# A change to a kernel

A Trainium2 kernel in Tile for eight cores. Each change is traced through the code before it is run; then its result is given, and at the end why.

## The inputs

From the reference program:

~~~python
kernel_name = 'mk_prb_d1_jaxref_r8_7fb352'
~~~

The reference program's inputs, by name, type and shape, before any split over the cores:

~~~text
L0_attn_x: bfloat16 [4, 1024, 128]
L0_attn_ln1_w: bfloat16 [128]
L0_attn_ln1_b: bfloat16 [128]
L0_attn_wqkv_w: bfloat16 [128, 384]
L0_attn_wg_w: bfloat16 [128, 128]
L0_attn_wo_w: bfloat16 [128, 128]
L0_attn_gn_w: bfloat16 [2]
L0_attn_gn_b: bfloat16 [2]
L0_attn_ln2_w: bfloat16 [128]
L0_attn_ln2_b: bfloat16 [128]
L0_attn_w1_w: bfloat16 [128, 128]
L0_attn_w1_b: bfloat16 [128]
L0_attn_w2_w: bfloat16 [128, 128]
L0_attn_w2_b: bfloat16 [128]
L0_ffn_Wfc_s: bfloat16 [128, 512]
L0_ffn_bfc_s: bfloat16 [512]
L0_ffn_Wproj_s: bfloat16 [512, 128]
L0_ffn_bproj_s: bfloat16 [128]
L0_ffn_Wr: bfloat16 [128, 8]
L0_ffn_Wfc: bfloat16 [8, 128, 512]
L0_ffn_bfc: bfloat16 [8, 512]
L0_ffn_Wproj: bfloat16 [8, 512, 128]
L0_ffn_bproj: bfloat16 [8, 128]
~~~

## The kernel

This version passes the check below. Lines that stand in the diff are not repeated here, as marked.

~~~python
import numpy as np
import concourse.bass as bass
import concourse.tile as tile
from concourse import mybir
from concourse.libnrt import (
    PhysicalAddress,
    get_dma_mask_from_physical,
    logical_to_physical_core_id,
)
BF = mybir.dt.bfloat16
F32 = mybir.dt.float32
ALU = mybir.AluOpType
ACTF = mybir.ActivationFunctionType
P = 128
S = 1024
HALF = 512
NJ = 4
HD = 64
ROT = 32
EPS = 1e-5
NE = 8
def input_shard_spec():
    return {"L0_attn_x": (("core_a", "core_b"), "hbm", None)}
def _bf16(a):
    import ml_dtypes
    return np.ascontiguousarray(np.asarray(a, np.float32).astype(ml_dtypes.bfloat16))
def _tables():
    half = np.arange(0, ROT, 2, dtype=np.float64)
    inv = 1.0 / 10000.0 ** (half / ROT)
    t = np.arange(S, dtype=np.float64)
    fr = np.repeat(t[:, None] * inv, 2, axis=-1)
    sv = (half + 0.4 * ROT) / (1.4 * ROT)
    sc = sv[None, :] ** (((t - S // 2) / 512.0)[:, None])
    sc = np.concatenate([sc, sc], -1)
    cos, sin = np.cos(fr), np.sin(fr)
    sgn = np.where(np.arange(ROT) % 2 == 0, -1.0, 1.0)
    tab = np.zeros((2, P, 4, HALF), np.float64)
    for h in range(2):
        g = 1.0 - 2.0 ** (-5.0 - h)
        for w, (scale, dec) in enumerate(
            ((sc, g ** (t - HALF)), (1.0 / sc, g ** (HALF - t)))
        ):
            C = np.ones((S, HD))
            Sn = np.zeros((S, HD))
            C[:, :ROT] = cos * scale
            Sn[:, :ROT] = sin * scale * sgn
            C *= dec[:, None]
            Sn *= dec[:, None]
            for c in range(2):
                r = slice(c * HALF, (c + 1) * HALF)
                tab[c, h * HD : (h + 1) * HD, 2 * w] = C[r].T
                tab[c, h * HD : (h + 1) * HD, 2 * w + 1] = Sn[r].T
    bd = np.zeros((2, P, P))
    bd[1, :HD, :HD] = 1.0
    bd[1, HD:, HD:] = 1.0
# ... lines 56 to 62 stand in the diff
    x = ins["L0_attn_x"]
    out = outs[0]
    A = lambda n: ins["L0_attn_" + n]
    M = lambda n: ins["L0_ffn_" + n]
# ... lines 67 to 74 stand in the diff
        cp = st.enter_context(tc.tile_pool(name="cp", bufs=1))
        hp = st.enter_context(tc.tile_pool(name="hp", bufs=3))
        psf = st.enter_context(tc.psum_pool(name="psf", bufs=2))
        psp = st.enter_context(tc.psum_pool(name="psp", bufs=2))
        psa = st.enter_context(tc.psum_pool(name="psa", bufs=1))
# ... lines 80 to 109 stand in the diff
        tab = T([P, 4 * HALF + P], BF, "tab")
        nc.sync.dma_start(
            out=tab[:], in_=tab_d[bass.ds(par, 1), :, :].rearrange("a p f -> p (a f)")
        )
        wg = T([P, P], BF, "wg")
# ... lines 115 to 121 stand in the diff
            nc.sync.dma_start(
# ... lines 123 to 162 stand in the diff
                shared_outs=[s_rcv[:], g_rcv[:], gat[:]],
                sems=4,
            )
        )
        def peer(arm, rank):
            base = arm.logical - arm.logical % 8
            src = int(arm) % 128
            dst = logical_to_physical_core_id(base + rank, arm.node_id_4, trn_type="TRN2")
            pa = PhysicalAddress.from_phys(dst, node_id=arm.node_id_4)
            return pa.pnc, pa.rid, get_dma_mask_from_physical(src, dst)
        def exchange(dst, src, sem):
            for arm in tc.SwitchCoreId([mybir.EngineType.Pool], n=128):
                pnc, rid, mask = peer(arm, (arm.logical % 8) ^ 1)
                cc.remote_dma(
                    dst, src, remote_sem=sem, pid=pnc, routing_id=rid, dma_engine_mask=mask
                )
# ... lines 179 to 208 stand in the diff
        nc.scalar.copy(xT[:], xTp[:])
        xn = T([P, NJ, P], BF, "xn")
# ... lines 211 to 252 stand in the diff
            nc.vector.tensor_tensor(t1[:], a[:], tab[:, (2 * t) * HALF : (2 * t + 1) * HALF], ALU.mult)
# ... lines 254 to 387 stand in the diff
        lraw = T([P, 5, NE], F32, "lraw")
        nc.vector.tensor_copy(lraw[:], lp[:])
# ... lines 390 to 401 stand in the diff
        ms = T([P, NJ], F32, "ms")
        nc.vector.tensor_tensor(ms[:], mx[:, :, 0], mx[:, :, 1], ALU.add)
        dl = T([P, NJ, NE], F32, "dl")
        nc.vector.scalar_tensor_tensor(dl[:], L[:], 2.0, bc(ms[:]), ALU.mult, ALU.subtract)
        tg = T([P, NJ, NE], F32, "tg")
        nc.scalar.activation(tg[:], dl[:], ACTF.Tanh, scale=0.5)
        mk = T([P, NJ, NE], F32, "mk")
        nc.vector.tensor_tensor(mk[:], L[:], bc(mx[:, :, 1]), ALU.is_ge)
        tg2 = T([P, NJ, NE], F32, "tg2")
        nc.vector.tensor_scalar(tg2[:], tg[:], 0.5, 0.5, ALU.mult, ALU.add)
        gate = T([P, NJ, NE], F32, "gate")
# ... lines 413 to 430 stand in the diff
                nc.tensor.matmul(f[:], lhsT=lw, rhs=xnT[:], start=True, stop=True)
                nc.scalar.activation(
# ... lines 433 to 467 stand in the diff
            )
        for j in range(NJ):
            nc.tensor.matmul(
# ... lines 471 to 482 stand in the diff
                pnc, rid, mask = peer(arm, 0)
                for i in range(2):
                    js = slice(2 * i, 2 * i + 2)
                    cc.remote_dma(
                        gat[:, me, js, :], fin[:, js, :], remote_sem=cc.sems[2 + i],
# ... lines 488 to 501 stand in the diff
    return get_dma_mask_from_physical(src, int(arm) % 128)
~~~

## The check

Each version is built for the chip and then run in the instruction-level simulator with its race detector on. The run must end, and the outputs must be finite and agree with the reference within bounds. A version can fail by a data race, a semaphore race, a deadlock, NaN or inf, wrong values, a read of memory that it has not written, or a refusal by the build. The simulator fills memory that was never written with NaN and refuses most reads of bytes that still belong to an earlier tile. Tile gives a tile its slot at its first write; tiles of one tag take their slots in the order in which the code first writes them, while other ready work may be reordered; a deadlock over slots is found when the kernel is built.

## Change 1, to the kernel above

~~~diff
--- before.py
+++ after.py
@@ -56,7 +56,7 @@
     return np.concatenate([tab.reshape(2, P, 4 * HALF), bd], axis=2)
 def _consts():
     ident = np.eye(P)
-    tri = np.concatenate([np.triu(np.ones((P, P))), np.ones((P, HALF - P))], 1)
+    tri = np.triu(np.ones((P, P)))
     return np.concatenate([ident, tri, np.ones((P, P))], 1)
 def kernel(tc: tile.TileContext, ins: dict, outs: list) -> None:
     nc = tc.nc
@@ -67,8 +67,8 @@
     tab_d = nc.inline_tensor(_bf16(_tables()), name="rot_tab")
     con_d = nc.inline_tensor(_bf16(_consts()), name="con_tab")
     blk = np.zeros((P, P), np.float32)
-    blk[:HD, :HD] = 1.0
-    blk[HD:, HD:] = 1.0
+    blk[:HD, :HD] = 1.0 / 256.0
+    blk[HD:, HD:] = 1.0 / 256.0
     blk_d = nc.inline_tensor(blk, name="blk_tab")
     import contextlib
     with contextlib.ExitStack() as st:
@@ -80,30 +80,33 @@
         pst = st.enter_context(tc.psum_pool(name="pst", bufs=3))
         def T(shape, dt, name):
             return cp.tile(list(shape), dt, name=name)
+        def at(shape, dt=F32):
+            return pst.tile(list(shape), dt, name="at", tag="at")
         xt = T([P, NJ, P], BF, "xt")
-        nc.sync.dma_start(out=xt[:], in_=x[0].rearrange("(j p) d -> p j d", p=P))
-        con = T([P, 6 * P], BF, "con")
-        nc.sync.dma_start(out=con[:], in_=con_d[:, :])
+        nc.sync.dma_start(out=xt[:], in_=x[0].rearrange("(p j) d -> p j d", j=NJ))
+        con = T([P, 3 * P], BF, "con")
+        nc.scalar.dma_start(out=con[:], in_=con_d[:, :])
         ident = con[:, 0:P]
-        tri = con[:, P : P + HALF]
-        ones = con[:, P + HALF : 2 * P + HALF]
-        def pcol(ap, name):
+        tri = con[:, P : 2 * P]
+        ones = con[:, 2 * P : 3 * P]
+        def pcol(eng, ap, name):
             t = T([P, 1], BF, name)
-            nc.sync.dma_start(out=t[:], in_=ap.rearrange("(p o) -> p o", o=1))
+            eng.dma_start(out=t[:], in_=ap.rearrange("(p o) -> p o", o=1))
             return t
         pid = nc.sync.partition_id()
         par = pid % 2
-        wqkv = T([P, 2, 3, HD], BF, "wqkv")
-        nc.sync.dma_start(
-            out=wqkv[:], in_=A("wqkv_w").rearrange("p (h t d) -> p h t d", h=2, t=3)
-        )
-        wr = T([P, NE], BF, "wr")
-        nc.sync.dma_start(out=wr[:], in_=M("Wr")[:, :])
-        ln1w, ln1b = pcol(A("ln1_w"), "ln1w"), pcol(A("ln1_b"), "ln1b")
+        wqkv = T([P, 3, 2, HD], BF, "wqkv")
+        wq_v = A("wqkv_w").rearrange("p (h t d) -> p t h d", h=2, t=3)
+        for h in range(2):
+            nc.sync.dma_start(out=wqkv[:, :, h, :], in_=wq_v[:, :, h, :])
         wfs = T([P, 512], BF, "wfs")
         nc.scalar.dma_start(out=wfs[:], in_=M("Wfc_s")[:, :])
         bf_all = T([P, 9, 4], BF, "bf_all")
         nc.scalar.dma_start(out=bf_all[:, 8, :], in_=M("bfc_s").rearrange("(p c) -> p c", c=4))
+        ln1w = pcol(nc.sync, A("ln1_w"), "ln1w")
+        ln1b = pcol(nc.sync, A("ln1_b"), "ln1b")
+        wr = T([P, NE], BF, "wr")
+        nc.scalar.dma_start(out=wr[:], in_=M("Wr")[:, :])
         wps = T([P, 4, P], BF, "wps")
         nc.scalar.dma_start(out=wps[:], in_=M("Wproj_s").rearrange("(p c) d -> p c d", c=4))
         nc.scalar.dma_start(out=bf_all[:, 0:8, :], in_=M("bfc").rearrange("e (p c) -> p e c", c=4))
@@ -115,7 +118,7 @@
         nc.sync.dma_start(out=wg[:], in_=A("wg_w")[:, :])
         wf = T([P, NE, 512], BF, "wf")
         wp = T([P, NE, 4, P], BF, "wp")
-        for e0 in range(0, NE, 2):
+        def load_experts(e0):
             nc.sync.dma_start(
                 out=wf[:, e0 : e0 + 2, :], in_=M("Wfc")[e0 : e0 + 2].rearrange("e p f -> p e f")
             )
@@ -123,40 +126,49 @@
                 out=wp[:, e0 : e0 + 2, :, :].rearrange("p e c d -> p e (c d)"),
                 in_=M("Wproj")[e0 : e0 + 2].rearrange("e (p c) d -> p e (c d)", c=4),
             )
-        blk_t = T([P, P], F32, "blk_t")
-        nc.sync.dma_start(out=blk_t[:], in_=blk_d[:, :])
-        wo = T([P, P], BF, "wo")
-        nc.sync.dma_start(out=wo[:], in_=A("wo_w")[:, :])
+        load_experts(0)
         gnw = T([P, 1], BF, "gnw")
         gnb = T([P, 1], BF, "gnb")
         for t, ap in ((gnw, A("gn_w")), (gnb, A("gn_b"))):
             for h in range(2):
-                nc.gpsimd.dma_start(
+                nc.sync.dma_start(
                     out=t[h * HD : (h + 1) * HD, :],
                     in_=ap[h : h + 1].partition_broadcast(HD),
                 )
+        wo = T([P, P], BF, "wo")
+        nc.sync.dma_start(out=wo[:], in_=A("wo_w")[:, :])
+        load_experts(2)
+        blk_t = T([P, P], F32, "blk_t")
+        nc.sync.dma_start(out=blk_t[:], in_=blk_d[:, :])
+        load_experts(4)
+        load_experts(6)
         w1 = T([P, P], BF, "w1")
         nc.sync.dma_start(out=w1[:], in_=A("w1_w")[:, :])
+        ln2w = pcol(nc.sync, A("ln2_w"), "ln2w")
+        ln2b = pcol(nc.sync, A("ln2_b"), "ln2b")
+        w1b = pcol(nc.sync, A("w1_b"), "w1b")
         w2 = T([P, P], BF, "w2")
         nc.sync.dma_start(out=w2[:], in_=A("w2_w")[:, :])
-        ln2w, ln2b = pcol(A("ln2_w"), "ln2w"), pcol(A("ln2_b"), "ln2b")
-        w1b = pcol(A("w1_b"), "w1b")
         bo = T([10, P], BF, "bo")
         nc.sync.dma_start(out=bo[0:8, :], in_=M("bproj")[:, :])
         nc.sync.dma_start(out=bo[8:9, :], in_=M("bproj_s").rearrange("(o d) -> o d", o=1))
         nc.sync.dma_start(out=bo[9:10, :], in_=A("w2_b").rearrange("(o d) -> o d", o=1))
         s_snd = T([P, P], F32, "s_snd")
         s_rcv = T([P, P], F32, "s_rcv")
-        g_snd = T([P, 8], F32, "g_snd")
-        g_rcv = T([P, 8], F32, "g_rcv")
+        g_snd = T([P, 2], F32, "g_snd")
+        g_rcv = T([P, 2], F32, "g_rcv")
         fin = T([P, NJ, P], BF, "fin")
         gat = T([P, 8, NJ, P], BF, "gat")
-        mhalf = T([P, 8], F32, "mhalf")
+        mhalf = T([P, NJ], F32, "mhalf")
         nc.gpsimd.memset(mhalf[:], -0.5)
-        vpad = T([P, NJ, 2, P], BF, "vpad")
-        nc.gpsimd.memset(vpad[:], 0.0)
+        vz = T([P, NJ, 3, HD], BF, "vz")
+        nc.vector.memset(vz[:, :, 1, :], 0.0)
         gT = T([10, HALF], BF, "gT")
-        nc.gpsimd.memset(gT[:], 1.0)
+        nc.vector.memset(gT[:], 1.0)
+        warm = T([P, 8], BF, "warm")
+        nc.vector.memset(warm[:], 0.0)
+        wact = T([P, 8], BF, "wact")
+        nc.scalar.activation(wact[:], warm[:], ACTF.Gelu_apprx_tanh)
         cc = st.enter_context(
             tc.collective(
                 replica_groups=[list(range(8))],
@@ -179,30 +191,21 @@
                 cc.wait_inc(sem, bin(mask).count("1"), acquire=[dst], expected_ns=1500)
         def ln_stats(src, name):
             st6 = T([P, NJ, 6], F32, name + "st")
+            mv = T([P, NJ, 2], F32, name + "mv")
             for j in range(NJ):
                 nc.vector.bn_stats(st6[:, j, :], src[:, j, :])
-            mean = T([P, NJ], F32, name + "mean")
-            nc.vector.tensor_tensor(mean[:], st6[:, :, 1], st6[:, :, 4], ALU.add)
-            nc.vector.tensor_scalar(mean[:], mean[:], 0.5, None, ALU.mult)
-            dd = T([P, NJ], F32, name + "dd")
-            nc.vector.tensor_tensor(dd[:], st6[:, :, 1], st6[:, :, 4], ALU.subtract)
-            d2 = T([P, NJ], F32, name + "d2")
-            nc.vector.scalar_tensor_tensor(d2[:], dd[:], 0.25, dd[:], ALU.mult, ALU.mult)
-            vs = T([P, NJ], F32, name + "vs")
-            nc.vector.tensor_tensor(vs[:], st6[:, :, 2], st6[:, :, 5], ALU.add)
-            var = T([P, NJ], F32, name + "var")
-            nc.vector.scalar_tensor_tensor(var[:], vs[:], 1.0 / P, d2[:], ALU.mult, ALU.add)
-            return mean, var
-        mean, var = ln_stats(xt, "l1")
-        pw = T([P, 2 * NJ], F32, "pw")
-        nc.vector.tensor_scalar(pw[:, 0:NJ], var[:], EPS, None, ALU.add)
-        nc.vector.scalar_tensor_tensor(
-            pw[:, NJ:], pw[:, 0:NJ], EPS, var[:], ALU.mult, ALU.add
-        )
-        rs = T([P, 2 * NJ], F32, "rs")
-        nc.gpsimd.tensor_tensor(rs[:, 0:NJ], pw[:, 0:NJ], mhalf[:, 0:NJ], ALU.pow)
-        nc.gpsimd.tensor_tensor(rs[:, NJ:], pw[:, NJ:], mhalf[:, 0:NJ], ALU.pow)
-        xTp = pst.tile([P, HALF], BF, name="at", tag="at")
+            for j in range(NJ):
+                nc.vector.bn_aggr(mv[:, j, :], st6[:, j, :])
+            return mv
+        mv = ln_stats(xt, "l1")
+        mean, var = mv[:, :, 0], mv[:, :, 1]
+        pw = T([P, 2, NJ], F32, "pw")
+        rs = T([P, 2, NJ], F32, "rs")
+        nc.vector.tensor_scalar(pw[:, 0, :], var, EPS, None, ALU.add)
+        nc.gpsimd.tensor_tensor(rs[:, 0, :], pw[:, 0, :], mhalf[:], ALU.pow)
+        nc.vector.scalar_tensor_tensor(pw[:, 1, :], pw[:, 0, :], EPS, var, ALU.mult, ALU.add)
+        nc.gpsimd.tensor_tensor(rs[:, 1, :], pw[:, 1, :], mhalf[:], ALU.pow)
+        xTp = at([P, HALF], BF)
         for j in range(NJ):
             nc.tensor.transpose(xTp[:, j * P : (j + 1) * P], xt[:, j, :], ident)
         xT = T([P, HALF], BF, "xT")
@@ -211,42 +214,35 @@
         h0 = T([P, NJ, P], BF, "h0")
         for j in range(NJ):
             nc.vector.tensor_scalar(
-                xn[:, j, :], xt[:, j, :], mean[:, j : j + 1], rs[:, j : j + 1], ALU.subtract, ALU.mult
-            )
-        for j in range(NJ):
-            nc.vector.tensor_scalar(
-                h0[:, j, :], xt[:, j, :], mean[:, j : j + 1], rs[:, NJ + j : NJ + j + 1],
-                ALU.subtract, ALU.mult,
-            )
-        xnTp = pst.tile([P, HALF], BF, name="at", tag="at")
+                xn[:, j, :], xt[:, j, :], mv[:, j, 0:1], rs[:, 0, j : j + 1], ALU.subtract, ALU.mult
+            )
+        xnTp = at([P, HALF], BF)
         for j in range(NJ):
             nc.tensor.transpose(xnTp[:, j * P : (j + 1) * P], xn[:, j, :], ident)
         xnT = T([P, HALF], BF, "xnT")
-        nc.vector.tensor_copy(xnT[:], xnTp[:])
-        hTp = pst.tile([P, HALF], BF, name="at", tag="at")
+        nc.scalar.copy(xnT[:], xnTp[:])
+        for j in range(NJ):
+            nc.vector.tensor_scalar(
+                h0[:, j, :], xt[:, j, :], mv[:, j, 0:1], rs[:, 1, j : j + 1], ALU.subtract, ALU.mult
+            )
+        hTp = at([P, HALF], BF)
         for j in range(NJ):
             nc.tensor.transpose(hTp[:, j * P : (j + 1) * P], h0[:, j, :], ident)
         hT = T([P, HALF], BF, "hT")
-        nc.vector.tensor_scalar(hT[:], hTp[:], ln1w[:], ln1b[:], ALU.mult, ALU.add)
-        wsw = T([P, 2, 2, HD], BF, "wsw")
-        nc.gpsimd.memset(wsw[:], 0.0)
-        for t in range(2):
-            nc.gpsimd.tensor_copy(wsw[:, :, t, 0:ROT:2], wqkv[:, :, t, 1:ROT:2])
-            nc.gpsimd.tensor_copy(wsw[:, :, t, 1:ROT:2], wqkv[:, :, t, 0:ROT:2])
-        wq2 = T([P, 2, 2, HD], BF, "wq2")
-        nc.gpsimd.tensor_copy(
-            wq2[:].rearrange("p t h d -> p h t d"), wqkv[:, :, 0:2, :]
+        nc.vector.tensor_scalar(
+            hT[:].rearrange("d (p j) -> d j p", j=NJ),
+            hTp[:].rearrange("d (j p) -> d j p", j=NJ),
+            ln1w[:], ln1b[:], ALU.mult, ALU.add,
         )
-        wv2 = T([P, 2, HD], BF, "wv2")
-        nc.gpsimd.tensor_copy(wv2[:], wqkv[:, :, 2, :])
-        ws2 = T([P, 2, 2, HD], BF, "ws2")
-        nc.gpsimd.tensor_copy(ws2[:].rearrange("p t h d -> p h t d"), wsw[:])
+        ws = T([P, 2, 2, HD], BF, "ws")
+        nc.gpsimd.tensor_copy(ws[:, :, :, 0::2], wqkv[:, 0:2, :, 1::2])
+        nc.gpsimd.tensor_copy(ws[:, :, :, 1::2], wqkv[:, 0:2, :, 0::2])
         qk = []
         for t in (1, 0):
-            a = pst.tile([P, HALF], F32, name="at", tag="at")
-            nc.tensor.matmul(a[:], lhsT=wq2[:, t].rearrange("p h d -> p (h d)"), rhs=hT[:], start=True, stop=True)
-            b = pst.tile([P, HALF], F32, name="at", tag="at")
-            nc.tensor.matmul(b[:], lhsT=ws2[:, t].rearrange("p h d -> p (h d)"), rhs=hT[:], start=True, stop=True)
+            a = at([P, HALF])
+            nc.tensor.matmul(a[:], lhsT=wqkv[:, t].rearrange("p h d -> p (h d)"), rhs=hT[:], start=True, stop=True)
+            b = at([P, HALF])
+            nc.tensor.matmul(b[:], lhsT=ws[:, t].rearrange("p h d -> p (h d)"), rhs=hT[:], start=True, stop=True)
             t1 = T([P, HALF], BF, f"t1_{t}")
             t2 = T([P, HALF], BF, f"t2_{t}")
             r = T([P, HALF], BF, f"rt_{t}")
@@ -254,134 +250,36 @@
             nc.vector.tensor_tensor(t2[:], b[:], tab[:, (2 * t + 1) * HALF : (2 * t + 2) * HALF], ALU.mult)
             nc.vector.tensor_tensor(r[:], t1[:], t2[:], ALU.add)
             qk.append(r)
-        kT, qT = qk
-        vp = pst.tile([P, NJ, P], F32, name="at", tag="at")
-        for j in range(NJ):
-            nc.tensor.matmul(
-                vp[:, j, :], lhsT=hT[:, j * P : (j + 1) * P], rhs=wv2[:].rearrange("p h d -> p (h d)"),
-                start=True, stop=True,
-            )
+            if t == 1:
+                kT = r
+                vp = at([P, NJ, 2, HD])
+                for j in range(NJ):
+                    nc.tensor.matmul(
+                        vp[:, j].rearrange("p h d -> p (h d)"), lhsT=hT[:, j * P : (j + 1) * P], rhs=wqkv[:, 2].rearrange("p h d -> p (h d)"),
+                        start=True, stop=True,
+                    )
+                nc.scalar.copy(vz[:, :, 0::2, :], vp[:])
+                ktp = at([P, NJ, P], BF)
+                for j in range(NJ):
+                    nc.tensor.transpose(ktp[:, j, :], kT[:, j * P : (j + 1) * P], ident)
+                kt = T([P, NJ, P], BF, "kt")
+                nc.scalar.copy(kt[:], ktp[:])
+                sp = at([P, NJ, P])
+                for i in (3, 0, 1, 2):
+                    for j in range(i + 1):
+                        nc.tensor.matmul(
+                            sp[:, i, :], lhsT=kt[:, j, :], rhs=vz[:, j, 0::2, :],
+                            start=(j == 0), stop=(j == i),
+                        )
+                nc.vector.tensor_copy(s_snd[:], sp[:, 3, :])
+                exchange(s_rcv[:], s_snd[:], cc.sems[0])
+        qT = qk[1]
+        sm = T([P, 3, P], BF, "sm")
+        nc.vector.memset(sm[:], 0.0)
         for h in range(2):
-            nc.vector.tensor_copy(
-                vpad[:, :, h, h * HD : (h + 1) * HD], vp[:, :, h * HD : (h + 1) * HD]
-            )
-        ktp = pst.tile([P, NJ, P], BF, name="at", tag="at")
-        for j in range(NJ):
-            nc.tensor.transpose(ktp[:, j, :], kT[:, j * P : (j + 1) * P], ident)
-        kt = T([P, NJ, P], BF, "kt")
-        nc.scalar.copy(kt[:], ktp[:])
-        sp = pst.tile([P, 2, P], F32, name="at", tag="at")
-        for h in range(2):
-            for j in range(NJ):
-                nc.tensor.matmul(
-                    sp[:, h, :], lhsT=kt[:, j, :], rhs=vpad[:, j, h, :],
-                    start=(j == 0), stop=(j == NJ - 1),
-                )
-        s_a = T([P, P], F32, "s_a")
-        nc.scalar.copy(s_a[:], sp[:, 0, :])
-        nc.vector.tensor_tensor(s_snd[:], sp[:, 1, :], s_a[:], ALU.add)
-        exchange(s_rcv[:], s_snd[:], cc.sems[0])
-        gp = pst.tile([P, HALF], F32, name="at", tag="at")
-        nc.tensor.matmul(gp[:], lhsT=wg[:], rhs=hT[:], start=True, stop=True)
-        th = T([P, HALF], F32, "th")
-        nc.scalar.activation(th[:], gp[:], ACTF.Tanh, scale=0.5)
-        gs = T([P, HALF], F32, "gs")
-        nc.vector.tensor_copy(gs[:], gp[:])
-        u = T([P, HALF], F32, "u")
-        nc.scalar.activation(u[:], th[:], ACTF.Square, scale=-1.0, bias=1.0)
-        u4 = T([P, HALF], F32, "u4")
-        nc.gpsimd.tensor_scalar(u4[:], u[:], 4.0, None, ALU.add)
-        ru = T([P, HALF], F32, "ru")
-        nc.vector.reciprocal(ru[:], u4[:])
-        mt = T([P, HALF], F32, "mt")
-        nc.gpsimd.tensor_scalar(mt[:], ru[:], 8.0, -1.0, ALU.mult, ALU.add)
-        mish = T([P, HALF], BF, "mish")
-        nc.gpsimd.tensor_tensor(mish[:], mt[:], gs[:], ALU.mult)
-        Pm = T([P, 2, NJ, HALF], BF, "Pm")
-        for j in range(NJ):
-            w = HALF - P * j
-            for h in range(2):
-                hs = slice(h * HD, (h + 1) * HD)
-                sc = pst.tile([P, HALF], F32, name="at", tag="at")
-                nc.tensor.matmul(
-                    sc[:, 0:w], lhsT=kT[hs, j * P : (j + 1) * P], rhs=qT[hs, j * P : HALF],
-                    start=True, stop=True,
-                )
-                nc.vector.tensor_tensor(Pm[:, h, j, 0:w], sc[:, 0:w], tri[:, 0:w], ALU.mult)
-        s0 = T([P, P], BF, "s0")
-        nc.vector.tensor_tensor(s0[:], s_rcv[:], tab[:, 4 * HALF : 4 * HALF + P], ALU.mult)
-        rp = pst.tile([P, HALF], F32, name="at", tag="at")
-        for j in range(NJ):
-            for h in range(2):
-                nc.tensor.matmul(
-                    rp[:, j * P : HALF], lhsT=vpad[:, j, h, :], rhs=Pm[:, h, j, 0 : HALF - P * j],
-                    start=(j == 0 and h == 0), stop=False,
-                )
-        nc.tensor.matmul(rp[:], lhsT=s0[:], rhs=qT[:], start=False, stop=True)
-        nc.vector.bn_stats(g_snd[:, 0:6], rp[:])
-        ret = T([P, HALF], F32, "ret")
-        nc.scalar.copy(ret[:], rp[:])
-        nc.vector.tensor_tensor(g_snd[:, 6:7], g_snd[:, 1:2], g_snd[:, 1:2], ALU.mult)
-        nc.vector.tensor_tensor(g_snd[:, 7:8], g_snd[:, 4:5], g_snd[:, 4:5], ALU.mult)
-        exchange(g_rcv[:], g_snd[:], cc.sems[1])
-        gsum = T([P, 8], F32, "gsum")
-        nc.vector.tensor_tensor(gsum[:], g_snd[:], g_rcv[:], ALU.add)
-        gps = pst.tile([P, 8], F32, name="at", tag="at")
-        nc.tensor.matmul(gps[:], lhsT=blk_t[:], rhs=gsum[:], start=True, stop=True)
-        gg = T([P, 8], F32, "gg")
-        nc.vector.tensor_copy(gg[:], gps[:])
-        gm = T([P, 1], F32, "gm")
-        nc.vector.tensor_tensor(gm[:], gg[:, 1:2], gg[:, 4:5], ALU.add)
-        nc.vector.tensor_scalar(gm[:], gm[:], 1.0 / 256.0, None, ALU.mult)
-        e2a = T([P, 1], F32, "e2a")
-        nc.vector.tensor_tensor(e2a[:], gg[:, 6:7], gg[:, 7:8], ALU.add)
-        e2b = T([P, 1], F32, "e2b")
-        nc.vector.tensor_tensor(e2b[:], gg[:, 2:3], gg[:, 5:6], ALU.add)
-        e2c = T([P, 1], F32, "e2c")
-        nc.vector.tensor_scalar(e2c[:], e2b[:], 1.0 / 65536.0, EPS, ALU.mult, ALU.add)
-        e2 = T([P, 1], F32, "e2")
-        nc.vector.scalar_tensor_tensor(e2[:], e2a[:], 1.0 / 256.0, e2c[:], ALU.mult, ALU.add)
-        gm2 = T([P, 1], F32, "gm2")
-        nc.vector.tensor_tensor(gm2[:], gm[:], gm[:], ALU.mult)
-        gv = T([P, 1], F32, "gv")
-        nc.vector.tensor_tensor(gv[:], e2[:], gm2[:], ALU.subtract)
-        grs = T([P, 1], F32, "grs")
-        nc.gpsimd.tensor_tensor(grs[:], gv[:], mhalf[:, 0:1], ALU.pow)
-        ga = T([P, 1], F32, "ga")
-        nc.vector.tensor_tensor(ga[:], grs[:], gnw[:], ALU.mult)
-        gma = T([P, 1], F32, "gma")
-        nc.vector.tensor_tensor(gma[:], gm[:], ga[:], ALU.mult)
-        gb = T([P, 1], F32, "gb")
-        nc.vector.tensor_tensor(gb[:], gnb[:], gma[:], ALU.subtract)
-        rn = T([P, HALF], BF, "rn")
-        nc.vector.tensor_scalar(rn[:], ret[:], ga[:], gb[:], ALU.mult, ALU.add)
-        yT = T([P, HALF], BF, "yT")
-        nc.vector.tensor_tensor(yT[:], rn[:], mish[:], ALU.mult)
-        yp = pst.tile([P, NJ, P], F32, name="at", tag="at")
-        for j in range(NJ):
-            nc.tensor.matmul(yp[:, j, :], lhsT=yT[:, j * P : (j + 1) * P], rhs=wo[:], start=True, stop=True)
-        y = T([P, NJ, P], BF, "y")
-        nc.vector.tensor_tensor(y[:], yp[:], xn[:], ALU.add)
-        m2, v2 = ln_stats(y, "l2")
-        v2e = T([P, NJ], F32, "v2e")
-        nc.vector.tensor_scalar(v2e[:], v2[:], EPS, None, ALU.add)
-        r2 = T([P, NJ], F32, "r2")
-        nc.gpsimd.tensor_tensor(r2[:], v2e[:], mhalf[:, 0:NJ], ALU.pow)
-        z0 = T([P, NJ, P], BF, "z0")
-        for j in range(NJ):
-            nc.vector.tensor_scalar(
-                z0[:, j, :], y[:, j, :], m2[:, j : j + 1], r2[:, j : j + 1], ALU.subtract, ALU.mult
-            )
-        zTp = pst.tile([P, HALF], BF, name="at", tag="at")
-        for j in range(NJ):
-            nc.tensor.transpose(zTp[:, j * P : (j + 1) * P], z0[:, j, :], ident)
-        zT = T([P, HALF], BF, "zT")
-        nc.vector.tensor_scalar(zT[:], zTp[:], ln2w[:], ln2b[:], ALU.mult, ALU.add)
-        fp = pst.tile([P, HALF], F32, name="at", tag="at")
-        nc.tensor.matmul(fp[:], lhsT=w1[:], rhs=zT[:], start=True, stop=True)
-        ge = T([P, HALF], BF, "ge")
-        nc.scalar.activation(ge[:], fp[:], ACTF.Gelu, bias=w1b[:])
-        lp = pst.tile([P, 5, NE], F32, name="at", tag="at")
+            hs = slice(h * HD, (h + 1) * HD)
+            nc.vector.tensor_copy(sm[hs, :, hs], sp[hs, 0:3, hs])
+        lp = at([P, 5, NE])
         for j in range(NJ):
             nc.tensor.matmul(lp[:, j, :], lhsT=xT[:, j * P : (j + 1) * P], rhs=wr[:], start=True, stop=True)
         nc.tensor.matmul(lp[:, 4, :], lhsT=ones, rhs=wr[:], start=True, stop=True)
@@ -390,12 +288,12 @@
         bc = lambda ap: ap.unsqueeze(2).broadcast_to([P, NJ, NE])
         lt = T([P, NJ, NE], F32, "lt")
         nc.vector.tensor_tensor(
-            lt[:], lraw[:, 4:5, :].broadcast_to([P, NJ, NE]), bc(mean[:]), ALU.mult
+            lt[:], lraw[:, 4:5, :].broadcast_to([P, NJ, NE]), bc(mean), ALU.mult
         )
         ld = T([P, NJ, NE], F32, "ld")
         nc.vector.tensor_tensor(ld[:], lraw[:, 0:NJ, :], lt[:], ALU.subtract)
         L = T([P, NJ, NE], F32, "L")
-        nc.vector.tensor_tensor(L[:], ld[:], bc(rs[:, 0:NJ]), ALU.mult)
+        nc.vector.tensor_tensor(L[:], ld[:], bc(rs[:, 0, :]), ALU.mult)
         mx = T([P, NJ, 8], F32, "mx")
         for j in range(NJ):
             nc.vector.max(mx[:, j, :], L[:, j, :])
@@ -413,18 +311,118 @@
         nc.vector.tensor_tensor(gate[:], tg2[:], mk[:], ALU.mult)
         gbf = T([P, NJ, NE], BF, "gbf")
         nc.vector.tensor_copy(gbf[:], gate[:])
-        gTp = pst.tile([NE, HALF], BF, name="at", tag="at")
+        Pm = T([P, NJ, 2, P], BF, "Pm")
+        for i2 in range(2):
+            sc = at([P, 2, 2, P])
+            for ii in range(2):
+                cs = slice((2 * i2 + ii) * P, (2 * i2 + ii + 1) * P)
+                for h in range(2):
+                    hs = slice(h * HD, (h + 1) * HD)
+                    nc.tensor.matmul(
+                        sc[:, ii, h, :], lhsT=kT[hs, cs], rhs=qT[hs, cs], start=True, stop=True
+                    )
+            nc.vector.tensor_tensor(
+                Pm[:, 2 * i2 : 2 * i2 + 2].rearrange("p i h q -> p (i h) q"),
+                sc[:].rearrange("p i h q -> p (i h) q"),
+                tri.unsqueeze(1).broadcast_to([P, 4, P]),
+                ALU.mult,
+            )
+        rp = at([P, HALF])
+        vf = vz[:].rearrange("p j t d -> p j (t d)")
+        for j in range(NJ):
+            cs = slice(j * P, (j + 1) * P)
+            for h in range(2):
+                nc.tensor.matmul(
+                    rp[:, cs], lhsT=vf[:, j, h * HD : h * HD + P], rhs=Pm[:, j, h, :],
+                    start=(h == 0 and j == 0), stop=False,
+                )
+            if j > 0:
+                nc.tensor.matmul(rp[:, cs], lhsT=sm[:, j - 1, :], rhs=qT[:, cs], start=False, stop=False)
+        s0 = T([P, P], BF, "s0")
+        nc.vector.tensor_tensor(s0[:], s_rcv[:], tab[:, 4 * HALF : 4 * HALF + P], ALU.mult)
+        nc.tensor.matmul(rp[:], lhsT=s0[:], rhs=qT[:], start=False, stop=True)
+        gst = T([P, 6], F32, "gst")
+        nc.vector.bn_stats(gst[:], rp[:])
+        nc.vector.tensor_tensor(g_snd[:, 0:1], gst[:, 1:2], gst[:, 4:5], ALU.add)
+        gq1 = T([P, 2], F32, "gq1")
+        nc.vector.tensor_tensor(gq1[:], gst[:, 1:5:3], gst[:, 1:5:3], ALU.mult)
+        gq2 = T([P, 2], F32, "gq2")
+        nc.vector.scalar_tensor_tensor(gq2[:], gst[:, 2:6:3], 1.0 / 256.0, gq1[:], ALU.mult, ALU.add)
+        nc.vector.tensor_tensor(g_snd[:, 1:2], gq2[:, 0:1], gq2[:, 1:2], ALU.add)
+        exchange(g_rcv[:], g_snd[:], cc.sems[1])
+        gp = at([P, HALF])
+        nc.tensor.matmul(gp[:], lhsT=wg[:], rhs=hT[:], start=True, stop=True)
+        th = T([P, HALF], F32, "th")
+        nc.scalar.activation(th[:], gp[:], ACTF.Tanh, scale=0.5)
+        gs = T([P, HALF], F32, "gs")
+        nc.vector.tensor_copy(gs[:], gp[:])
+        u = T([P, HALF], F32, "u")
+        nc.scalar.activation(u[:], th[:], ACTF.Square, scale=-1.0, bias=1.0)
+        u4 = T([P, HALF], F32, "u4")
+        nc.gpsimd.tensor_scalar(u4[:], u[:], 4.0, None, ALU.add)
+        ru = T([P, HALF], F32, "ru")
+        for j in range(NJ):
+            nc.vector.reciprocal(ru[:, j * P : (j + 1) * P], u4[:, j * P : (j + 1) * P])
+        mt = T([P, HALF], F32, "mt")
+        nc.gpsimd.tensor_scalar(mt[:], ru[:], 8.0, -1.0, ALU.mult, ALU.add)
+        mish = T([P, HALF], BF, "mish")
+        nc.gpsimd.tensor_tensor(mish[:], mt[:], gs[:], ALU.mult)
+        wob = T([P, P], BF, "wob")
+        nc.vector.tensor_scalar(wob[:], wo[:], gnb[:], None, ALU.mult)
+        wow = T([P, P], F32, "wow")
+        nc.vector.tensor_scalar(wow[:], wo[:], gnw[:], None, ALU.mult)
+        gps = at([P, 2])
+        nc.tensor.matmul(gps[:], lhsT=blk_t[:], rhs=g_snd[:], start=True, stop=False)
+        nc.tensor.matmul(gps[:], lhsT=blk_t[:], rhs=g_rcv[:], start=False, stop=True)
+        gg = T([P, 2], F32, "gg")
+        nc.vector.tensor_copy(gg[:], gps[:])
+        gm2 = T([P, 1], F32, "gm2")
+        nc.vector.tensor_tensor(gm2[:], gg[:, 0:1], gg[:, 0:1], ALU.mult)
+        gv = T([P, 1], F32, "gv")
+        nc.vector.scalar_tensor_tensor(gv[:], gg[:, 1:2], EPS, gm2[:], ALU.add, ALU.subtract)
+        grs = T([P, 1], F32, "grs")
+        nc.gpsimd.tensor_tensor(grs[:], gv[:], mhalf[:, 0:1], ALU.pow)
+        yT = T([P, HALF], BF, "yT")
+        nc.vector.scalar_tensor_tensor(yT[:], rp[:], gg[:, 0:1], mish[:], ALU.subtract, ALU.mult)
+        woa = T([P, P], BF, "woa")
+        nc.vector.tensor_scalar(woa[:], wow[:], grs[:], None, ALU.mult)
+        yp = at([P, NJ, P])
+        for j in range(NJ):
+            nc.tensor.matmul(yp[:, j, :], lhsT=ident, rhs=xn[:, j, :], start=(j == 0), stop=False)
+            nc.tensor.matmul(yp[:, j, :], lhsT=mish[:, j::NJ], rhs=wob[:], start=False, stop=False)
+        for j in range(NJ):
+            nc.tensor.matmul(yp[:, j, :], lhsT=yT[:, j::NJ], rhs=woa[:], start=False, stop=(j == NJ - 1))
+        mv2 = ln_stats(yp, "l2")
+        v2e = T([P, NJ], F32, "v2e")
+        nc.vector.tensor_scalar(v2e[:], mv2[:, :, 1], EPS, None, ALU.add)
+        r2 = T([P, NJ], F32, "r2")
+        nc.gpsimd.tensor_tensor(r2[:], v2e[:], mhalf[:], ALU.pow)
+        y = T([P, NJ, P], F32, "y")
+        nc.vector.tensor_tensor(y[:], yp[:], xt[:], ALU.add)
+        z0 = T([P, NJ, P], BF, "z0")
+        for j in range(NJ):
+            nc.vector.tensor_scalar(
+                z0[:, j, :], yp[:, j, :], mv2[:, j, 0:1], r2[:, j : j + 1], ALU.subtract, ALU.mult
+            )
+        zTp = at([P, HALF], BF)
+        for j in range(NJ):
+            nc.tensor.transpose(zTp[:, j * P : (j + 1) * P], z0[:, j, :], ident)
+        zT = T([P, HALF], BF, "zT")
+        nc.vector.tensor_scalar(zT[:], zTp[:], ln2w[:], ln2b[:], ALU.mult, ALU.add)
+        fp = at([P, HALF])
+        nc.tensor.matmul(fp[:], lhsT=w1[:], rhs=zT[:], start=True, stop=True)
+        gTp = at([NE, HALF], BF)
         for j in range(NJ):
             nc.tensor.transpose(gTp[:, j * P : (j + 1) * P], gbf[:, j, :], ident)
         nc.vector.tensor_copy(gT[0:NE, :], gTp[:])
         acc = psa.tile([P, NJ, P], F32, name="acc")
-        nc.tensor.matmul(
-            acc[:].rearrange("p j d -> p (j d)"), lhsT=ident, rhs=xt[:].rearrange("p j d -> p (j d)"),
-            start=True, stop=False,
-        )
+        ge = T([P, HALF], BF, "ge")
+        macc = None
         order = [8] + list(range(NE))
         for e in order:
             hT_e = hp.tile([P, 4, HALF], BF, name="hid", tag="hid")
+            if e == NE - 1:
+                nc.scalar.activation(ge[:], fp[:], ACTF.Gelu, bias=w1b[:])
             for c in range(4):
                 f = psf.tile([P, HALF], F32, name="fc", tag="fc")
                 lw = wfs[:, c::4] if e == 8 else wf[:, e, c::4]
@@ -433,35 +431,33 @@
                     hT_e[:, c, :], f[:], ACTF.Gelu_apprx_tanh, bias=bf_all[:, e, c : c + 1]
                 )
             if e == 8:
-                for j in range(NJ):
-                    for c in range(4):
+                for c in range(4):
+                    for j in range(NJ):
                         nc.tensor.matmul(
                             acc[:, j, :], lhsT=hT_e[:, c, j * P : (j + 1) * P], rhs=wps[:, c, :],
-                            start=False, stop=False,
+                            start=(c == 0 and j == 0), stop=False,
                         )
                 continue
             pr = psp.tile([P, NJ, P], F32, name="pr", tag="pr")
-            for j in range(NJ):
-                for c in range(4):
+            for c in range(4):
+                for j in range(NJ):
                     nc.tensor.matmul(
                         pr[:, j, :], lhsT=hT_e[:, c, j * P : (j + 1) * P], rhs=wp[:, e, c, :],
-                        start=(c == 0), stop=(c == 3),
+                        start=(c == 0 and j == 0), stop=(c == 3 and j == NJ - 1),
                     )
             if e < NE - 1:
-                tm = hp.tile([P, NJ, P], BF, name="tm", tag="tm")
+                tm = hp.tile([P, NJ, P], BF if e else F32, name="tm", tag="tm" if e else "tm0")
                 nc.vector.tensor_tensor(
                     tm[:], pr[:], gate[:, :, e : e + 1].broadcast_to([P, NJ, P]), ALU.mult
                 )
-                nc.tensor.matmul(
-                    acc[:].rearrange("p j d -> p (j d)"), lhsT=ident, rhs=tm[:].rearrange("p j d -> p (j d)"),
-                    start=False, stop=False,
-                )
+                if macc is None:
+                    macc = tm
+                else:
+                    nc.gpsimd.tensor_tensor(macc[:], macc[:], tm[:], ALU.add)
+                if e == 5:
+                    nc.gpsimd.tensor_tensor(macc[:], macc[:], y[:], ALU.add)
             else:
                 last = pr
-        nc.tensor.matmul(
-            acc[:].rearrange("p j d -> p (j d)"), lhsT=ident, rhs=y[:].rearrange("p j d -> p (j d)"),
-            start=False, stop=False,
-        )
         for j in range(NJ):
             nc.tensor.matmul(
                 acc[:, j, :], lhsT=gT[:, j * P : (j + 1) * P], rhs=bo[:], start=False, stop=False
@@ -471,12 +467,12 @@
                 acc[:, j, :], lhsT=ge[:, j * P : (j + 1) * P], rhs=w2[:], start=False, stop=(j == NJ - 1)
             )
         accs = T([P, NJ, P], F32, "accs")
-        nc.vector.tensor_copy(accs[:], acc[:])
+        nc.vector.tensor_tensor(accs[:], acc[:], macc[:], ALU.add)
         for j in range(NJ):
             nc.vector.scalar_tensor_tensor(
                 fin[:, j, :], last[:, j, :], gate[:, j, NE - 1 : NE], accs[:, j, :], ALU.mult, ALU.add
             )
-        ov = out.rearrange("b s d -> (b s) d").rearrange("(r j p) d -> p r j d", r=8, j=NJ)
+        ov = out.rearrange("b s d -> (b s) d").rearrange("(r p j) d -> p r j d", r=8, j=NJ)
         for arm in tc.SwitchCoreId([mybir.EngineType.Pool, mybir.EngineType.SP], n=128):
             me = arm.logical % 8
             if me != 0:
@@ -488,14 +484,12 @@
                         pid=pnc, routing_id=rid, dma_engine_mask=mask,
                     )
             else:
-                base = arm.logical
                 n = sum(bin(peer_mask(arm, r)).count("1") for r in range(1, 8))
                 nc.sync.dma_start(out=ov[:, 0], in_=fin[:])
                 for i in range(2):
                     js = slice(2 * i, 2 * i + 2)
-                    cc.wait_inc(cc.sems[2 + i], n, acquire=[gat[:]], expected_ns=1500)
-                    for j in range(2 * i, 2 * i + 2):
-                        nc.sync.dma_start(out=ov[:, 1:8, j, :], in_=gat[:, 1:8, j, :])
+                    cc.wait_inc(cc.sems[2 + i], n, acquire=[gat[:, :, js, :]], expected_ns=1500)
+                    nc.sync.dma_start(out=ov[:, 1:8, js, :], in_=gat[:, 1:8, js, :])
 def peer_mask(arm, rank):
     base = arm.logical - arm.logical % 8
     src = logical_to_physical_core_id(base + rank, arm.node_id_4, trn_type="TRN2")
~~~

### Trace

1. Hunks in the diff's order.
- Constants: `tri` becomes 128 wide, and `blk` is scaled by 1/256.
- Loads: token order becomes `(p j)`, `con` becomes 3P wide, `wqkv` becomes [P,3,2,64], and queues change.
- Setup: `load_experts` is interleaved with other loads, `g_snd`/`g_rcv` become [P,2], and `vz`, `warm`, `wact` are new.
- LayerNorm: `bn_aggr` fills `mv`, and `rs` becomes [P,2,4].
- Projections: `hT` is written permuted, `ws` is new, and `vp`, `ktp`, `sp` move inside the loop.
- Attention: `sm` is new, `Pm` covers diagonal chunks only, and `sc` is one tile [P,2,2,P] of tag `at`.
- Group norm: `gst`, `gq1`, `gq2`, and `gps` from two matmuls.
- Output: `wob`, `woa`, and `yp` accumulated in one bank.
- MoE: start flags are per bank, `macc` is on gpsimd, and the stores are merged.

2. Constants. `con` holds ident 0:128, tri 128:256 and ones 256:384, which matches `[ident, tri, ones]`. For `blk`, 64 channels x 2 cores x 2 half-means is 256 terms, so `gg[:, 0:1]` is the mean. The second moment takes M2/256 plus mean squared for each half of 256 elements, and the same 1/256 averages it. The values agree.

3. Token order. `xt[p, j]` is token 4p+j. `hTp` column j*128+p goes through `hT[:].rearrange("d (p j) -> d j p", j=NJ)` to column 4p+j, so `hT` is sequential, as `tab` needs. `mish[:, j::NJ]` and `yT[:, j::NJ]` pick tokens 4p+j, matching `xn[:, j, :]`. `xT`, `xnT`, `gate` and `acc` stay in (j p) order, and `ov` uses `(r p j)`. This closes.

4. Are the slots of `at` able to deadlock? There are three banks, first written in this order: xTp, xnTp, hTp, a, b, vp, ktp, sp, a, b, lp, sc, sc, rp, gp, gps, yp, zTp, fp, gTp. `sp` stays live past the second a and b, which take the other two slots and are freed by `t1` and `t2`. `rp` lives until `yT`; gp and gps take the other two, and yp takes gp's slot after `th` and `gs`. `fp` lives until `ge` at e=7, with zTp and gTp beside it. No wait needs a later tile's slot. The bank count is 2+2+1+3 = 8, unchanged.

5. Does shared-bank accumulation lose sums? In `sp`, i=3 runs first to its stop. The start of i=0 clears bits but not data, and each later group finishes before the next starts, so its data stays. For `rp`, start occurs only at j=0,h=0; columns of j=1 find clear bits and overwrite, then accumulate. `yp` starts at j=0 only, and `acc` at e=8,c=0,j=0; `pr` likewise. The PSUM page of the Trainium skill states exactly this idiom for disjoint columns. Closed.

6. Padding. `vz` middle block is zeroed; `vz[:, :, 0::2, :]` is filled from `vp`. `vf` at h=0 is [v0,0] and at h=1 [0,v1]. `sm` is zeroed, then its diagonal blocks are copied from prefix sums 0..2, used for j=1..3. All bytes are written before use.

7. The score tile: `sc = at([P, 2, 2, P])` is 2*2*128*4 = 2048 bytes, one whole bank. Trip i2=0, ii=0, h=0: `lhsT=kT[hs, cs], rhs=qT[hs, cs]` with hs 0:64, so K=64 at row 0, output bytes 0..511. Next h=1: hs 64:128, row tile at 64, output bytes 512..1023 of the same bank. Then ii=1 repeats, rows 0 and 64, and i2=1 has the same shape.

8. Does anything keep these two matmuls apart? The TensorE page of the Trainium skill says the row position comes from the operands' start partition, and that matmuls on different row groups run concurrently, about 4 ns apart. The outputs are on all four quadrants of one bank. The PSUM page says different row tiles cannot access the same bank at once, that software must synchronise them, and that overlapping writes raise a collision even at disjoint columns. Tile gives two TensorE instructions of one tensor queue order only, and names this case as the one it leaves open. No other-engine instruction stands between h=0 and h=1. The removed code gave each `(j, h)` its own `sc` tile, so the separation went with the removed block. This stays open.

9. Does the `bo` matmul with K=10 show the same thing? It always starts at row 0 and its neighbours on `acc` have K=128; no two different row tiles of one mode alternate there. It differs from `sc`.

10. MoE tail. `tm` for e=0 is F32 under tag `tm0`, allocated once, and becomes `macc`; gpsimd adds e=1..6 and `y` at e=5, all in SBUF. `accs` reads one PSUM input, `acc`, and `macc`. `y` carries `yp + xt`, replacing two identity matmuls. Values hold.

11. Exchange and gather. `s_snd` is written before `exchange`, `g_snd` by both column writes. The last wait acquires `gat[:, :, js, :]`, and the store reads that same slice with ranks 1:8. Counts `n` are unchanged.

12. Operands. `yT` and `z0` take one PSUM tensor input each. gpsimd touches `pw`, `u`, `ru`, `gv`, `tm`, `y`, all SBUF. `bn_stats` on `yp` and `rp` is a VectorE PSUM read. In the `sp` matmul rhs is [P,2,64] against an output of [P,128], equal in 128 elements; no printed line decides more.

13. Weighing: arithmetic, slots and accumulation close. The one place left without a closing line is `sc`, where row tiles 0 and 64 write one bank back to back on each of four ii trips. It recurs on every schedule, since both writes sit on TensorE next to each other. The forecast is a PSUM bank conflict reported as a race, with some doubt over whether the check models row-tile overlap.

Verdict before the run: it fails with a data race (chance of passing: 41 in 100).

### Result

The version failed with a data race.

~~~text
concourse.bass_interp.WorkerRaceCondition: Worker process crashed during simulation: 1 (exit code 1), 2 (exit code 1), 3 (exit code 1), 4 (exit code 1), 5 (exit code 1), 6 (exit code 1), 7 (exit code 1), 8 (exit code 1)
Worker 1 raised bass_rust.PsumBankConflict: PSUM bank conflict (core 0): PE WRITE(at_581) and the earlier PE WRITE(at_581) both use PSUM bank 5, partitions 0-31, and nothing orders them: the earlier instruction is PE instruction #174 and engine PE is only synchronized with PE instructions through #150. PSUM collision: two Tensor Engine matmuls from different row tiles (stationary operands at SBUF partitions 0 and 64, tiling mode 64x128) write the same PSUM bank quadrant (partitions 0-127 and 0-127) without ordering. The PE array runs different row tiles of one tiling mode concurrently; on trn2 [cut]
Prior Instruction I-582 :  PE Matmult wait:S[DVE_88]>=33 out=[dt.float32@at_581_set:[[512, 128], [1, 128]]] in=[dt.bfloat16@rt_0_539_set:[[512, 64], [1, 128]], dt.bfloat16@rt_1_247_set:[[512, 64], [1, 128]]] start_tensor_calc=True stop_tensor_calc=True tile_size=(64, 128) tile_position=(0, 0) ldweights=False  layer=timed_kernel
Current Instruction I-583 :  PE Matmult out=[dt.float32@at_581_set+128:[[512, 128], [1, 128]]] in=[dt.bfloat16@rt_0_539_set+32768:[[512, 64], [1, 128]], dt.bfloat16@rt_1_247_set+32768:[[512, 64], [1, 128]]] start_tensor_calc=True stop_tensor_calc=True tile_size=(64, 128) tile_position=(64, 0) ldweights=False  layer=timed_kernel
Prior Instruction Traceback:
File "kernel.py", line 321, in kernel
nc.tensor.matmul(
Current Instruction Traceback:
File "kernel.py", line 321, in kernel
~~~

## Trying a fix

Steps 7 and 8 found it: `at_581` is the first `sc`; I-582 (`tile_position=(0, 0)`) and I-583 (`(64, 0)`) both write bank 5 unordered. A repair can separate head banks; splitting `sc` by head keeps diagonal-only scores. No other printed place alternates row tiles.

~~~diff
--- before.py
+++ after.py
@@ -314,18 +314,18 @@
         Pm = T([P, NJ, 2, P], BF, "Pm")
         for i2 in range(2):
-            sc = at([P, 2, 2, P])
-            for ii in range(2):
-                cs = slice((2 * i2 + ii) * P, (2 * i2 + ii + 1) * P)
-                for h in range(2):
-                    hs = slice(h * HD, (h + 1) * HD)
+            for h in range(2):
+                hs = slice(h * HD, (h + 1) * HD)
+                sc = at([P, 2, P])
+                for ii in range(2):
+                    cs = slice((2 * i2 + ii) * P, (2 * i2 + ii + 1) * P)
                     nc.tensor.matmul(
-                        sc[:, ii, h, :], lhsT=kT[hs, cs], rhs=qT[hs, cs], start=True, stop=True
+                        sc[:, ii, :], lhsT=kT[hs, cs], rhs=qT[hs, cs], start=True, stop=True
                     )
-            nc.vector.tensor_tensor(
-                Pm[:, 2 * i2 : 2 * i2 + 2].rearrange("p i h q -> p (i h) q"),
-                sc[:].rearrange("p i h q -> p (i h) q"),
-                tri.unsqueeze(1).broadcast_to([P, 4, P]),
-                ALU.mult,
-            )
+                nc.vector.tensor_tensor(
+                    Pm[:, 2 * i2 : 2 * i2 + 2, h, :],
+                    sc[:],
+                    tri.unsqueeze(1).broadcast_to([P, 2, P]),
+                    ALU.mult,
+                )
         rp = at([P, HALF])
         vf = vz[:].rearrange("p j t d -> p j (t d)")
~~~

Each `sc` now receives one row tile only, and a bank passes to the other head only after VectorE has read the earlier tile. Four `sc` tiles replace two in tag `at`; each is freed by its own product into `Pm`, so three slots suffice and `rp` follows. The values of `Pm` are unchanged. The remaining risk is a later fault in group norm, the expert tail or the gather that the early stop hid. Chance of passing: 85 in 100.

The patched version passed the check.

The pass confirms that one bank per head and `i2` trip removes the reported conflict and that three `at` slots carry the four `sc` tiles; the patched version was not run on a chip. The patch cures the fault. It gives up the product over both heads: four products into `Pm` replace two, and with three slots a later `sc` may wait for an earlier one's product. The diagonal-only scores stay.

## Why change 1 failed

The deciding rule is on the PSUM page of the Trainium skill: different row tiles may run at once and must not write one bank and quadrant unsynchronised. Tile leaves two TensorE writes to queue order, which is not enough here. Before the change, `sc` was allocated inside the `h` loop, so the two heads could not write one bank without VectorE's read of the earlier tile between them.

A chip would be harmed, by the PSUM page: such writes raised error 1004 at 4 or more fp32 columns per matmul, and each matmul here writes 128. The failing kernel on a chip: not run.

The trace in hindsight. The forecast was right, and steps 7 and 8 decided it. The result settles the doubt in step 13 about "whether the check models row-tile overlap": it does, and the pair it names is the first that step 7 lists. The closings of steps 2 to 6 and 9 to 12 are not what this message tests; the patched version keeps that code but for the score tiles, so its pass supports them in the simulator only. The tile order in step 4 now has four `sc` in place of two, and the build found no deadlock. Step 12 leaves one matmul shape to unprinted behaviour, and the build accepted it. No second fault showed.

To carry over. When a change packs matmuls that contract fewer than 128 partitions, such as these per-head ones, into one PSUM bank, check the operands' start partitions.
